# A change to a kernel

A Trainium2 kernel in Tile. Each change is traced through the code before it is run; then its result is given, and at the end why.

## The kernel

This version passes the check below.

~~~python
from contextlib import ExitStack
import concourse.bass as bass
import concourse.tile as tile
from concourse import mybir
from concourse.bass import ds, ts
from concourse.masks import make_identity
from concourse._compat import with_exitstack
F32 = mybir.dt.float32
F32R = mybir.dt.float32r
DRAM = bass.MemoryType.DRAM
AF = mybir.ActivationFunctionType
ALU = mybir.AluOpType
AX = mybir.AxisListType
PSUM = bass.MemoryType.PSUM
P = 128
NB = 512
EPS = 1e-5
NEG_INF = -1.0e9
@with_exitstack
def kernel_body(
    ctx: ExitStack,
    tc: tile.TileContext,
    x: bass.AP,
    conv_w: bass.AP,
    conv_b: bass.AP,
    wq: bass.AP,
    bq: bass.AP,
    wk: bass.AP,
    bk: bass.AP,
    wv: bass.AP,
    bv: bass.AP,
    wo: bass.AP,
    bo: bass.AP,
    proj_w: bass.AP,
    proj_b: bass.AP,
    weight_t: bass.AP,
    bias: bass.AP,
    gate_t: bass.AP,
    ics: bass.AP,
    ocs: bass.AP,
    out: bass.AP,
):
    nc = tc.nc
    T, D = x.shape
    E = ics.shape[0]
    W, HE = wq.shape
    DH = 64
    NT = T // P
    DC = D // P
    NW = conv_w.shape[0]
    WC = W // P
    NHP = HE // P
    NG = T // NB
    BPG = NB // P
    NH2 = D // NB
    QC = 32
    QSCALE = 1.0 / (DH**0.5)
    def pool(stack, name, bufs, **kw):
        return stack.enter_context(tc.tile_pool(name=name, bufs=bufs, reuse_waits="tile", **kw))
    const = pool(ctx, "const", 1)
    spill = pool(ctx, "spill", 1, space=DRAM)
    small = pool(ctx, "small", 4)
    banks = {n: pool(ctx, f"ps_{n}", 2, space=PSUM) for n in ("mm", "acc", "tr", "sm")}
    def bank(kind, shape, name):
        return banks[kind].tile(shape, F32, name=name, tag=kind)
    fw = pool(ctx, "fw", 1)
    sw = fw.tile([P, DC, D], F32R, name="sw")
    tables = fw.tile([8 * E, D], F32R, name="tables")
    hbias = fw.tile([P, D], F32, name="hbias")
    b1 = ctx.enter_context(ExitStack())
    cwp = pool(b1, "cwp", 6)
    up = pool(b1, "up", 1)
    vp05 = pool(b1, "vp05", 1)
    ring = b1.enter_context(ExitStack())
    xring = pool(ring, "xring", 6, side="right")
    xwp = pool(ring, "xwp", 3, side="right")
    vsp = pool(ring, "vsp", 1, side="right")
    xnp = pool(ring, "xnp", 2, side="right")
    x1 = {}
    def load_x(t):
        x1[t] = xring.tile([P, D], F32, name=f"x1_{t}", tag="x1")
        nc.sync.dma_start(out=x1[t], in_=x[ts(t, P), :])
    raws = []
    for n in range(DC):
        if n in (0, 2, 6):
            load_x(len(x1))
        raw = cwp.tile([P, D], F32, name=f"raw_{n}", tag="cw")
        nc.sync.dma_start(out=raw, in_=weight_t[ts(n, P), :])
        raws.append(raw)
    load_x(len(x1))
    def pin(ins):
        tc.keep_in_program_order(ins)
    ident = const.tile([P, P], F32, name="ident")
    make_identity(nc, ident)
    nhalf = const.tile([P, 1], F32, name="nhalf")
    nc.gpsimd.memset(nhalf, -0.5)
    gate_sb = const.tile([P, DC, QC], F32, name="gate_sb")
    nc.gpsimd.memset(gate_sb, 0.0)
    nc.scalar.dma_start(out=gate_sb[:, :, 0:E], in_=gate_t.rearrange("(c p) e -> p c e", p=P))
    fold = const.tile([P, E], F32, name="fold")
    lower = const.tile([8 * E, 1], F32, name="lower")
    sides = const.tile([8 * E, 1], F32, name="sides")
    def small_constants():
        nc.vector.tensor_copy(fold, ident[:, 0:E])
        for j in range(1, 4):
            nc.vector.tensor_tensor(fold, fold, ident[:, ds(j * QC, E)], ALU.add)
        half = ident[0 : 8 * E, 0 : 8 * E].rearrange("p (g h j) -> p g h j", g=2, h=2)[:, :, 1, :]
        nc.vector.tensor_reduce(lower, half, AX.XY, ALU.add)
        nc.vector.tensor_scalar(sides, lower, -2.0, 1.0, ALU.mult, ALU.add)
    def table_loads(tmp):
        raw = tmp.tile([8 * E, 2, D], F32, name="tables_raw", tag="y")[:, 0, :]
        for n, src in enumerate((ics, ocs)):
            nc.gpsimd.dma_start(
                out=raw[ts(n, 4 * E), :], in_=src.unsqueeze(0).broadcast_to([4, E, D])
            )
        return raw
    def table_terms(tmp, raw):
        upper = tmp.tile([8 * E, 2, D], F32R, name="tables_upper", tag="y")[:, 0, :]
        nc.scalar.copy(upper, raw)
        pin(nc.vector.tensor_scalar(raw, raw, lower, None, ALU.mult))
        nc.vector.scalar_tensor_tensor(tables, upper.bitcast(F32), sides, raw, ALU.mult, ALU.add)
    conv_b_sb = const.tile([P, NW], F32, name="conv_b_sb")
    bq_sb = const.tile([P, NHP], F32, name="bq_sb")
    bk_sb = const.tile([P, NHP], F32, name="bk_sb")
    bv_sb = const.tile([P, NHP], F32, name="bv_sb")
    bo_sb = const.tile([P, WC], F32, name="bo_sb")
    def normalize(dst, src, name, pinned=False):
        stats = small.tile([P, NH2, 6], F32, name=f"st_{name}", tag="stats")
        for h in range(NH2):
            ins = nc.vector.bn_stats(out=stats[:, h, :], in_=src[:, ts(h, NB)])
            if pinned:
                pin(ins)
        mv = small.tile([P, 2], F32, name=f"mv_{name}", tag="mv")
        nc.vector.bn_aggr(out=mv, in_=stats)
        rstd = small.tile([P, 1], F32, name=f"rs_{name}", tag="rstd")
        nc.vector.tensor_scalar(rstd, mv[:, 1:2], EPS, None, ALU.add)
        nc.gpsimd.tensor_tensor(rstd, rstd, nhalf, ALU.pow)
        nc.vector.tensor_scalar(dst, src, mv[:, 0:1], rstd, ALU.subtract, ALU.mult)
    class Ffn:
        def __init__(self, name, work, xnp, first, end, row, ahead, after):
            self.name, self.work, self.xnp, self.first, self.end = name, work, xnp, first, end
            self.row, self.ahead, self.after = row, ahead, after
            self.xns, self.xnTs, self.lgps, self.routs, self.rTs, self.oscs, self.ys = ({} for _ in range(7))
        def norm(self, t):
            self.ahead(t)
            xt = self.row(t)
            xn = self.xnp.tile([P, D], F32, name=f"xn_{self.name}_{t}", tag="xn")
            normalize(xn, xt, f"{self.name}_{t}", self.first < t < self.first + 5)
            nc.gpsimd.tensor_tensor(xt, xt, hbias, ALU.add)
            self.xns[t] = xn
        def transpose(self, t):
            xn = self.xns.pop(t)
            xnT = self.work.tile([P, DC, P], F32, name=f"xnT_{self.name}_{t}", tag="xnT", bufs=3)
            for h in range(DC // 4):
                tr = bank("tr", [P, 4, P], f"tr_{self.name}_{t}_{h}")
                for c in range(4):
                    nc.tensor.transpose(tr[:, c, :], xn[:, ts(4 * h + c, P)], ident)
                if h % 2 == 0:
                    nc.scalar.copy(xnT[:, 4 * h : 4 * h + 4, :], tr)
                else:
                    nc.vector.tensor_copy(xnT[:, 4 * h : 4 * h + 4, :], tr)
            self.xnTs[t] = xnT
        def gate(self, t):
            xnT = self.xnTs[t]
            lgp = bank("sm", [P, P], f"lgp_{self.name}_{t}")
            for c in range(DC):
                nc.tensor.matmul(
                    lgp[ts(c % 4, QC), :],
                    lhsT=gate_sb[:, c, :],
                    rhs=xnT[:, c, :],
                    start=(c < 4),
                    stop=(c >= DC - 4),
                )
            lgs = small.tile([P, P], F32, name=f"lgs_{self.name}_{t}", tag="lgs", bufs=2)
            nc.scalar.copy(lgs, lgp)
            self.lgps[t] = lgs
        def route(self, t):
            lg = bank("sm", [P, E], f"lg_{self.name}_{t}")
            nc.tensor.matmul(lg, lhsT=self.lgps.pop(t), rhs=fold, start=True, stop=True)
            nmax = small.tile([P, 1], F32, name=f"nm_{self.name}_{t}", tag="nmax")
            nc.vector.tensor_reduce(nmax, lg, AX.X, ALU.max, negate=True)
            rout = small.tile([P, E], F32, name=f"ro_{self.name}_{t}", tag="rout")
            rsum = small.tile([P, 1], F32, name=f"rsum_{self.name}_{t}", tag="rsum")
            nc.scalar.activation(rout, lg, AF.Exp, bias=nmax, accum_out=rsum)
            nc.vector.reciprocal(rsum, rsum)
            rhl = small.tile([P, 4, 2, E], F32R, name=f"rhl_{self.name}_{t}", tag="rhl")
            copies = rout.unsqueeze(1).broadcast_to([P, 4, E])
            nc.vector.tensor_scalar(rhl[:, :, 0, :], copies, rsum, None, ALU.mult)
            nc.vector.scalar_tensor_tensor(
                rhl[:, :, 1, :], copies, rsum, rhl[:, :, 0, :].bitcast(F32), ALU.mult, ALU.subtract
            )
            self.routs[t] = rhl
        def turn(self, t):
            rt = bank("sm", [8 * E, P], f"rt_{self.name}_{t}")
            nc.tensor.transpose(rt, self.routs.pop(t).bitcast(F32).rearrange("p a b e -> p (a b e)"), ident)
            rT = small.tile([8 * E, P], F32R, name=f"rT_{self.name}_{t}", tag="rT", bufs=2)
            nc.vector.tensor_copy(rT, rt)
            self.rTs[t] = rT
        def scale(self, t):
            xnT, rT = self.xnTs.pop(t), self.rTs[t]
            yhl = self.work.tile([P, 2, DC, P], F32R, name=f"y_{self.name}_{t}", tag="y")
            for h in range(DC // 4):
                sc = bank("tr", [P, 4, P], f"is_{self.name}_{t}_{h}")
                for c in range(4):
                    nc.tensor.matmul(
                        sc[:, c, :],
                        lhsT=tables[0 : 4 * E, ts(4 * h + c, P)],
                        rhs=rT[0 : 4 * E, :],
                        start=True,
                        stop=True,
                    )
                y = xnT[:, 4 * h : 4 * h + 4, :]
                nc.vector.tensor_tensor(y, y, sc, ALU.mult)
                yh, yl = (yhl[:, n, 4 * h : 4 * h + 4, :] for n in range(2))
                nc.scalar.copy(yh, y)
                nc.gpsimd.tensor_tensor(yl, y, yh.bitcast(F32), ALU.subtract)
            self.ys[t] = yhl
        def out_scale(self, t):
            rT = self.rTs.pop(t)
            osc = self.work.tile([P, D], F32, name=f"os_{self.name}_{t}", tag="osc")
            for h in range(NH2):
                po = bank("acc", [P, NB], f"po_{self.name}_{t}_{h}")
                nc.tensor.matmul(
                    po,
                    lhsT=rT[4 * E : 8 * E, :],
                    rhs=tables[4 * E : 8 * E, ts(h, NB)],
                    start=True,
                    stop=True,
                )
                nc.scalar.mul(osc[:, ts(h, NB)], po, 0.5)
            self.oscs[t] = osc
        def main(self, t, h):
            y, osc, xrow = self.ys[t], self.oscs[t], self.row(t)
            pm = bank("mm", [P, NB], f"pm_{self.name}_{t}_{h}")
            for c in range(DC):
                for n in range(2):
                    nc.tensor.matmul(
                        pm,
                        lhsT=y[:, n, c, :],
                        rhs=sw[:, c, ts(h, NB)],
                        start=(c == 0 and n == 0),
                        stop=(c == DC - 1 and n == 1),
                    )
            o, xt = osc[:, ts(h, NB)], xrow[:, ts(h, NB)]
            nc.vector.tensor_tensor(o, pm, o, ALU.mult)
            nc.vector.tensor_tensor(xt, xt, o, ALU.add)
            if h == NH2 - 1:
                del self.ys[t], self.oscs[t]
        def fill(self):
            a, b = self.first, min(self.first + 2, self.end)
            return [
                lambda: [self.norm(n) for n in range(a, b)],
                lambda: self.transpose(a),
                lambda: self.gate(a),
                lambda: (self.route(a), self.on(self.transpose, a + 1)),
                lambda: (self.turn(a), self.on(self.gate, a + 1)),
                lambda: (self.scale(a), self.out_scale(a)),
                lambda: (self.on(self.route, a + 1), self.on(self.norm, a + 2)),
            ]
        def on(self, stage, t, *more):
            if self.first <= t < self.end:
                stage(t, *more)
        def run(self):
            for t in range(self.first, self.end):
                self.on(self.norm, t + 3)
                self.on(self.turn, t + 1)
                self.on(self.transpose, t + 2)
                self.on(self.scale, t + 1)
                self.on(self.main, t, 0)
                self.on(self.gate, t + 2)
                self.on(self.out_scale, t + 1)
                self.on(self.after, t - 1)
                self.on(self.main, t, 1)
                self.on(self.route, t + 2)
    NK = 6
    SCALES = (1.0 / 4, -1.0 / 6, -1.0 / 6, 1.0 / 24, 1.0 / 24, 1.0)
    HALVES = 2
    TH = T // HALVES
    NQ = TH // 4
    QT = P // 4
    TPH = NT // HALVES
    v_dram = [spill.tile([P, NK, TPH, DC * QT], F32, name=f"v_{half}") for half in range(HALVES)]
    x2, xws, V = {}, {}, {}
    def next_x(t):
        if t not in x1:
            load_x(t)
    def window(t):
        if t not in xws:
            xws[t] = xwp.tile([P, DC, P + 2], F32, name=f"xw_{t}", tag="xw")
            if t == 0:
                nc.gpsimd.memset(xws[t][:, :, 0:1], 0.0)
            if t == NT - 1:
                nc.gpsimd.memset(xws[t][:, :, P + 1 : P + 2], 0.0)
        return xws[t]
    def transform(t):
        xw = xws.pop(t)
        d = [xw[:, :, j : j + 4 * (QT - 1) + 1 : 4] for j in range(NK)]
        vs = vsp.tile([P, NK, DC, QT], F32, name=f"vs_{t}", tag="vs")
        v = [vs[:, k, :, :] for k in range(NK)]
        a, b, c, e, f, h = (
            vsp.tile([P, DC, QT], F32, name=f"wt_{t}_{n}", tag=f"wt{n}") for n in range(6)
        )
        nc.gpsimd.tensor_tensor(c, d[4], d[2], ALU.subtract)
        nc.gpsimd.tensor_tensor(e, d[3], d[1], ALU.subtract)
        nc.gpsimd.tensor_tensor(f, d[0], d[2], ALU.subtract)
        nc.gpsimd.tensor_tensor(h, d[5], d[3], ALU.subtract)
        nc.vector.scalar_tensor_tensor(a, d[2], -4.0, d[4], ALU.mult, ALU.add)
        nc.vector.scalar_tensor_tensor(b, d[1], -4.0, d[3], ALU.mult, ALU.add)
        nc.vector.tensor_tensor(v[1], a, b, ALU.add)
        nc.vector.tensor_tensor(v[2], a, b, ALU.subtract)
        nc.vector.scalar_tensor_tensor(v[3], e, 2.0, c, ALU.mult, ALU.add)
        nc.vector.scalar_tensor_tensor(v[4], e, -2.0, c, ALU.mult, ALU.add)
        nc.vector.scalar_tensor_tensor(v[0], f, 4.0, c, ALU.mult, ALU.add)
        nc.vector.scalar_tensor_tensor(v[5], e, -4.0, h, ALU.mult, ALU.add)
        nc.sync.dma_start(
            out=v_dram[t // TPH][:, :, t % TPH, :], in_=vs.rearrange("p k c q -> p k (c q)")
        )
    def load_v(half, vp, ks):
        for k in ks:
            V[half, k] = vp.tile([P, TPH, DC, QT], F32, name=f"v_{half}_{k}", tag=f"v{k}")
            nc.sync.dma_start(out=V[half, k].rearrange("p t c q -> p t (c q)"), in_=v_dram[half][:, k])
    def norm_transpose(t):
        xn = xnp.tile([P, D], F32, name=f"x2n_{t}", tag="xn")
        x2[t] = spill.tile([P, D], F32, name=f"x2_{t}")
        nc.sync.dma_start(out=x2[t], in_=x1[t])
        normalize(xn, x1.pop(t), f"x2_{t}")
        xw = window(t)
        for h in range(DC // 4):
            tr = bank("tr", [P, 4, P], f"tr2_{t}_{h}")
            for c in range(4):
                nc.tensor.transpose(tr[:, c, :], xn[:, ts(4 * h + c, P)], ident)
            cs = slice(4 * h, 4 * h + 4)
            nc.scalar.copy(xw[:, cs, 1 : P + 1], tr)
            if t > 0:
                nc.vector.tensor_copy(xws[t - 1][:, cs, P + 1 : P + 2], tr[:, :, 0:1])
            if t + 1 < NT:
                nc.vector.tensor_copy(window(t + 1)[:, cs, 0:1], tr[:, :, P - 1 : P])
        if t > 0:
            transform(t - 1)
        if t == NT - 1:
            transform(t)
        if t == TPH:
            load_g(0, 0)
            load_v(0, vp05, (0, 5))
        if t == TPH + 1:
            load_g(0, 1)
            taps(0, 0, (1, 2))
            taps(0, 0, (3, 4))
    gs, us = {}, {}
    def load_g(half, w):
        for j in range(3):
            gs[half, w, j] = cwp.tile([P, DC, P], F32, name=f"g_{half}_{w}_{j}", tag="cw")
            nc.sync.dma_start(out=gs[half, w, j], in_=conv_w[w, :, j])
    qkv_dram = [[spill.tile([P, TH], F32, name=f"qkv_{half}_{w}") for w in range(NW)] for half in range(HALVES)]
    def taps(half, w, ks):
        g = [gs[half, w, j] for j in range(3)]
        u = us.setdefault((half, w), {})
        for k in ks:
            u[k] = up.tile([P, DC, P], F32, name=f"u_{half}_{w}_{k}", tag=f"u{k}")
        su = up.tile([P, DC, P], F32, name=f"su_{half}_{w}_{ks[0]}", tag="su")
        if ks[0] == 1:
            pin(nc.vector.tensor_tensor(su, g[0], g[2], ALU.add))
            nc.vector.tensor_tensor(u[1], su, g[1], ALU.add)
            nc.vector.tensor_tensor(u[2], su, g[1], ALU.subtract)
        else:
            nc.vector.scalar_tensor_tensor(su, g[2], 4.0, g[0], ALU.mult, ALU.add)
            nc.vector.scalar_tensor_tensor(u[3], g[1], 2.0, su, ALU.mult, ALU.add)
            nc.vector.scalar_tensor_tensor(u[4], g[1], -2.0, su, ALU.mult, ALU.add)
    PAIRS = ((0, 5), (1, 2), (3, 4))
    def conv(half, mp):
        order = [(w, i) for w in range(NW) for i in range(len(PAIRS))]
        if half == 0:
            order.insert(1, order.pop(len(PAIRS)))
        ms = {}
        for at, (w, i) in enumerate(order):
            m = ms.setdefault(w, {})
            acc = bank("mm" if at % 2 == 0 else "acc", [P, 2, NQ], f"cv_{half}_{w}_{i}")
            for n, k in enumerate(PAIRS[i]):
                uk = gs[half, w, 0 if k == 0 else 2] if i == 0 else us[half, w][k]
                for c in range(DC):
                    nc.tensor.matmul(
                        acc[:, n, :].rearrange("p (t q) -> p t q", q=QT),
                        lhsT=uk[:, c, :],
                        rhs=V[half, k][:, :, c, :],
                        start=(c == 0),
                        stop=(c == DC - 1),
                    )
            for n, k in enumerate(PAIRS[i]):
                m[k] = mp.tile([P, NQ], F32, name=f"m_{half}_{w}_{k}", tag=f"m{k}", bufs=2 if i == 0 else 1)
                if k == 1:
                    nc.scalar.activation(
                        m[k], acc[:, n, :], AF.Identity, bias=conv_b_sb[:, w : w + 1], scale=SCALES[k]
                    )
                else:
                    nc.scalar.mul(m[k], acc[:, n, :], SCALES[k])
            if i == len(PAIRS) - 1:
                if half + 1 < HALVES or w + 2 < NW:
                    load_g(half + (w + 2) // NW, (w + 2) % NW)
                ahead = divmod(half * NW + w + 1, NW)
                if ahead[0] < HALVES:
                    taps(*ahead, (1, 2))
                y = mp.tile([P, NQ, 4], F32, name=f"y4_{half}_{w}", tag="y4")
                pp, rr = (mp.tile([P, NQ], F32, name=f"c_{half}_{w}_{n}", tag=f"c{n}", bufs=1) for n in range(2))
                qq, ss = m[2], m[4]
                nc.vector.tensor_tensor(pp, m[1], m[2], ALU.add)
                nc.vector.tensor_tensor(qq, m[1], m[2], ALU.subtract)
                nc.vector.tensor_tensor(rr, m[3], m[4], ALU.add)
                nc.vector.tensor_tensor(ss, m[3], m[4], ALU.subtract)
                nc.vector.tensor_tensor(m[0], m[0], pp, ALU.add)
                nc.vector.tensor_tensor(y[:, :, 0], m[0], rr, ALU.add)
                nc.vector.scalar_tensor_tensor(y[:, :, 1], ss, 2.0, qq, ALU.mult, ALU.add)
                nc.vector.scalar_tensor_tensor(y[:, :, 2], rr, 4.0, pp, ALU.mult, ALU.add)
                nc.vector.tensor_tensor(m[5], m[5], qq, ALU.add)
                nc.vector.scalar_tensor_tensor(y[:, :, 3], ss, 8.0, m[5], ALU.mult, ALU.add)
                nc.sync.dma_start(out=qkv_dram[half][w], in_=y.rearrange("p q j -> p (q j)"))
                if ahead[0] < HALVES:
                    taps(*ahead, (3, 4))
    def sign(*chunks):
        for c in chunks:
            pin(nc.scalar.activation(sw[:, c, :], raws[c], AF.Sign))
    with ExitStack() as ph:
        work = pool(ph, "work1", 2, side="right")
        ffn = Ffn("f1", work, xnp, 0, NT, lambda t: x1[t], next_x, norm_transpose)
        raw = table_loads(ffn.work)
        nc.gpsimd.dma_start(out=hbias, in_=bias.broadcast_to([P, D]))
        parts = ffn.fill()
        small_constants()
        nc.gpsimd.tensor_scalar(hbias, hbias, 0.5, None, ALU.mult)
        parts[0]()
        sign(0, 1)
        for part, chunks in zip(parts[1:], ((2,), (3,), (4,), (5,), (6, 7), ())):
            part()
            if part is parts[1]:
                table_terms(ffn.work, raw)
            sign(*chunks)
        for dst, src in ((conv_b_sb, conv_b), (bq_sb, bq), (bk_sb, bk), (bv_sb, bv), (bo_sb, bo)):
            tc.keep_in_program_order(nc.gpsimd.dma_start(out=dst, in_=src))
        ffn.run()
    vp14 = pool(b1, "vp14", 1)
    load_v(0, vp14, (1, 2, 3, 4))
    norm_transpose(NT - 1)
    ring.close()
    mp = pool(b1, "mp", 2)
    conv(0, mp)
    load_v(1, vp05, (0, 5))
    load_v(1, vp14, (1, 2, 3, 4))
    b2 = ctx.enter_context(ExitStack())
    aw = pool(b2, "aw", 1, side="right")
    qkvp = pool(b2, "qkvp", 2, side="right")
    qkvs = {}
    def load_qkv(g):
        qkvs[g] = qkvp.tile([P, NW, NB], F32, name=f"qkv_{g}", tag="qkv")
        half, at = divmod(g * NB, TH)
        for w in range(NW):
            nc.sync.dma_start(out=qkvs[g][:, w, :], in_=qkv_dram[half][w][:, ds(at, NB)])
    def load_rows(pl, w_dram, name, n):
        w_sb = pl.tile([P, w_dram.shape[0] // P, n], F32, name=name)
        pin(nc.sync.dma_start(out=w_sb, in_=w_dram.rearrange("(c p) n -> p c n", p=P)))
        return w_sb
    load_qkv(0)
    wv_sb, wq_sb, wk_sb = (load_rows(aw, a, n, HE) for a, n in ((wv, "wv_sb"), (wq, "wq_sb"), (wk, "wk_sb")))
    conv(1, mp)
    b1.close()
    b3 = ctx.enter_context(ExitStack())
    f2 = ctx.enter_context(ExitStack())
    rring = pool(b3, "rring", 8)
    rows, x3 = {}, {}
    def load_rows2(t):
        rows[t] = rring.tile([P, D], F32, name=f"xf_{t}", tag="x")
        nc.sync.dma_start(out=rows[t], in_=x3[t])
    def store(t):
        nc.sync.dma_start(out=out[ts(t, P), :], in_=rows.pop(t))
    with ExitStack() as ph:
        ow = pool(ph, "ow", 1)
        ap2 = pool(ph, "ap2", 2)
        ap4 = pool(ph, "ap4", 4)
        load_qkv(1)
        wo_sb, pw_sb = load_rows(ow, wo, "wo_sb", W), load_rows(ow, proj_w, "pw_sb", D)
        projb_sb = ow.tile([P, D], F32, name="projb_sb")
        nc.sync.dma_start(out=projb_sb, in_=proj_b.broadcast_to([P, D]))
        PPV = NB // P
        steps = [(g, hp) for g in range(NG) for hp in range(NHP)]
        vhs, qks, prs, pTs, oTs, accs = {}, {}, {}, {}, {}, {}
        def stage_qkv(g, hp):
            if hp == 0 and g > 0 and g + 1 < NG:
                load_qkv(g + 1)
            if hp == 1:
                for t in range(g * BPG, (g + 1) * BPG):
                    rows[t] = rring.tile([P, D], F32, name=f"xr_{t}", tag="x")
                    nc.sync.dma_start(out=rows[t], in_=x2[t])
            if 3 <= hp < 3 + BPG:
                xt = rows[g * BPG + hp - 3]
                pin(nc.gpsimd.tensor_tensor(xt, xt, projb_sb, ALU.add))
            if hp % PPV == 0:
                half = hp // PPV
                vh = ap2.tile([P, BPG, NB], F32, name=f"vh_{g}_{half}", tag="vh")
                for b in range(BPG):
                    pv = bank("mm", [P, NB], f"pv_{g}_{half}_{b}")
                    for c in range(WC):
                        nc.tensor.matmul(
                            pv,
                            lhsT=qkvs[g][:, 2 * WC + c, ts(b, P)],
                            rhs=wv_sb[:, c, ts(half, NB)],
                            start=(c == 0),
                            stop=(c == WC - 1),
                        )
                    if b % 2 == 0:
                        nc.scalar.copy(vh[:, b, :], pv)
                    else:
                        nc.vector.tensor_copy(vh[:, b, :], pv)
                vhs[g, half] = vh
            got = []
            for n, (w_sb, first) in enumerate(((wq_sb, 0), (wk_sb, WC))):
                pq = bank("mm", [P, NB], f"pq_{g}_{hp}_{n}")
                for c in range(WC):
                    nc.tensor.matmul(
                        pq,
                        lhsT=w_sb[:, c, ts(hp, P)],
                        rhs=qkvs[g][:, first + c, :],
                        start=(c == 0),
                        stop=(c == WC - 1),
                    )
                h = ap2.tile([P, NB], F32, name=f"qk_{g}_{hp}_{n}", tag=f"qk{n}")
                if n == 0:
                    nc.vector.tensor_scalar(h, pq, bq_sb[:, hp : hp + 1], QSCALE, ALU.add, ALU.mult)
                else:
                    nc.vector.tensor_scalar(h, pq, bk_sb[:, hp : hp + 1], None, ALU.add)
                got.append(h)
            qks[g, hp] = got
        def stage_softmax(g, hp):
            qh, kh = qks.pop((g, hp))
            sc = [bank("tr", [P, BPG, P], f"sc_{g}_{hp}_{j}") for j in range(2)]
            for b in range(BPG):
                for j in range(2):
                    nc.tensor.matmul(
                        sc[j][:, b, :],
                        lhsT=qh[ts(j, DH), ts(b, P)],
                        rhs=kh[ts(j, DH), ts(b, P)],
                        start=True,
                        stop=True,
                    )
            prs[g, hp] = []
            for j in range(2):
                p = ap4.tile([P, BPG, P], F32, name=f"p_{g}_{hp}_{j}", tag="p")
                nc.scalar.copy(p, sc[j])
                nc.gpsimd.affine_select(
                    out=p,
                    in_=p,
                    pattern=[[0, BPG], [-1, P]],
                    compare_op=ALU.is_ge,
                    fill=NEG_INF,
                    base=0,
                    channel_multiplier=1,
                )
                nmax = small.tile([P, BPG], F32, name=f"anm_{g}_{hp}_{j}", tag="anmax")
                nc.vector.tensor_reduce(nmax, p, AX.X, ALU.max, negate=True)
                asum = small.tile([P, BPG], F32, name=f"asum_{g}_{hp}_{j}", tag="asum")
                for b in range(BPG):
                    nc.scalar.activation(
                        p[:, b, :],
                        p[:, b, :],
                        AF.Exp,
                        bias=nmax[:, b : b + 1],
                        accum_out=asum[:, b : b + 1],
                    )
                nc.vector.reciprocal(asum, asum)
                nc.vector.tensor_tensor(p, p, asum.unsqueeze(2).broadcast_to([P, BPG, P]), ALU.mult)
                prs[g, hp].append(p)
        def stage_transpose(g, hp):
            pTs[g, hp] = []
            for j, p in enumerate(prs.pop((g, hp))):
                pt = bank("sm", [P, BPG, P], f"pt_{g}_{hp}_{j}")
                for b in range(BPG):
                    nc.tensor.transpose(pt[:, b, :], p[:, b, :], ident)
                pT = ap4.tile([P, BPG, P], F32, name=f"pT_{g}_{hp}_{j}", tag="pT")
                if j == 0:
                    nc.scalar.copy(pT, pt)
                else:
                    nc.vector.tensor_copy(pT, pt)
                pTs[g, hp].append(pT)
        def stage_values(g, hp):
            pT, vh = pTs.pop((g, hp)), vhs[g, hp // PPV]
            po = bank("sm", [P, BPG, P], f"ao_{g}_{hp}")
            for b in range(BPG):
                for j in range(2):
                    nc.tensor.matmul(
                        po[ts(j, DH), b, :],
                        lhsT=vh[:, b, ds((hp % PPV) * P + j * DH, DH)],
                        rhs=pT[j][:, b, :],
                        start=True,
                        stop=True,
                    )
            oT = ap2.tile([P, BPG, P], F32, name=f"oT_{g}_{hp}", tag="oT")
            nc.vector.tensor_scalar(oT, po, bv_sb[:, hp : hp + 1], None, ALU.add)
            oTs[g, hp] = oT
        def stage_wo(g, hp):
            oT = oTs.pop((g, hp)).rearrange("p b q -> p (b q)")
            if hp == 0:
                accs[g] = [bank("acc", [P, NB], f"acc_{g}_{m}") for m in range(WC)]
            for m in range(WC):
                nc.tensor.matmul(
                    accs[g][m],
                    lhsT=wo_sb[:, hp, ts(m, P)],
                    rhs=oT,
                    start=(hp == 0),
                    stop=(hp == NHP - 1),
                )
            if hp == NHP - 1:
                o2T = ap2.tile([P, WC, NB], F32, name=f"o2T_{g}", tag="o2T", bufs=1)
                for m in range(WC):
                    nc.scalar.activation(o2T[:, m, :], accs[g][m], AF.Identity, bias=bo_sb[:, m : m + 1])
                accs[g] = o2T
        def stage_proj(g):
            o2T = accs.pop(g)
            for b in range(BPG):
                for h in range(NH2):
                    pp = bank("mm", [P, NB], f"pp_{g}_{b}_{h}")
                    for m in range(WC):
                        nc.tensor.matmul(
                            pp,
                            lhsT=o2T[:, m, ts(b, P)],
                            rhs=pw_sb[:, m, ts(h, NB)],
                            start=(m == 0),
                            stop=(m == WC - 1),
                        )
                    xt = rows[g * BPG + b][:, ts(h, NB)]
                    nc.vector.tensor_tensor(xt, pp, xt, ALU.add)
                t = g * BPG + b
                x3[t] = spill.tile([P, D], F32, name=f"x3_{t}")
                nc.sync.dma_start(out=x3[t], in_=rows.pop(t))
        stages = (stage_qkv, stage_softmax, stage_transpose, stage_values, stage_wo)
        ended, parts = None, []
        for i in range(len(steps) + len(stages)):
            for n, stage in enumerate(stages):
                if 0 <= i - n < len(steps):
                    stage(*steps[i - n])
                if n == 0 and i == len(steps) - 1:
                    b2.close()
                    work = pool(f2, "work2", 2, side="right")
                    ffn = Ffn("f2", work, work, 0, NT, lambda t: rows[t], load_rows2, store)
                    parts = ffn.fill()
                if n == 1 and ended is not None:
                    stage_proj(ended)
                    ended = None
                if n in (1, 3) and i >= len(steps) and parts:
                    parts.pop(0)()
            last = i - (len(stages) - 1)
            if 0 <= last < len(steps) and steps[last][1] == NHP - 1:
                ended = steps[last][0]
    for part in parts:
        part()
    ffn.run()
    store(NT - 1)
    f2.close()
    b3.close()
def kernel(**inputs):
    import numpy as _np
    import concourse.bacc as _bacc
    import concourse.tile as _tile
    from concourse import mybir as _mybir
    from concourse.bass_utils import run_bass_kernel_spmd as _run
    i = {
        n.replace("L0_attn_", "").replace("L0_ffn_", ""): _np.asarray(v) for n, v in inputs.items()
    }
    def columns(b):
        return b.reshape(-1, P).T
    d, w3 = i["conv_w"].shape[1:]
    w = i["wq"].shape[0]
    laid = {
        "x": i["inputs"].reshape(-1, d),
        "conv_w": i["conv_w"].reshape(3, d // P, P, w3 // P, P).transpose(3, 2, 0, 1, 4),
        "conv_b": columns(i["conv_b"]),
        "wq": i["wq"].reshape(w, -1),
        "bq": columns(i["bq"]),
        "wk": i["wk"].reshape(w, -1),
        "bk": columns(i["bk"]),
        "wv": i["wv"].reshape(w, -1),
        "bv": columns(i["bv"]),
        "wo": i["wo"].reshape(-1, w),
        "bo": columns(i["bo"]),
        "proj_w": i["proj_w"],
        "proj_b": i["proj_b"].reshape(1, d),
        "weight_t": i["weight"].T,
        "bias": i["bias"].reshape(1, d),
        "gate_t": i["gate_w"].T,
        "ics": i["in_channel_scale"],
        "ocs": i["out_channel_scale"],
    }
    nc = _bacc.Bacc("TRN2", target_bir_lowering=False, num_devices=1)
    arrays, args = {}, []
    for name, a in laid.items():
        a = _np.ascontiguousarray(a)
        arrays[f"in_{name}_dram"] = a
        args.append(
            nc.dram_tensor(f"in_{name}_dram", a.shape, _mybir.dt.from_np(a.dtype), kind="ExternalInput").ap()
        )
    args.append(nc.dram_tensor("out_0_dram", laid["x"].shape, _mybir.dt.float32, kind="ExternalOutput").ap())
    with _tile.TileContext(nc) as tc:
        kernel_body(tc, *args)
    r = _run(nc, [arrays], core_ids=[0])
    return r.results[0]["out_0_dram"].reshape(i["inputs"].shape)
~~~

## The check

Each version is built for the chip and then run in the instruction-level simulator with its race detector on. The run must end, and the outputs must be finite and agree with the reference within bounds. A version can fail by a data race, a semaphore race, a deadlock, NaN or inf, wrong values, a read of memory that it has not written, or a refusal by the build. The simulator fills memory that was never written with NaN and refuses most reads of bytes that still belong to an earlier tile. Tile gives a tile its slot at its first write; tiles of one tag take their slots in the order in which the code first writes them, while other ready work may be reordered; a deadlock over slots is found when the kernel is built.

## Change 1, to the kernel above

~~~diff
--- before.py
+++ after.py
@@ -71,10 +71,12 @@
     cwp = pool(b1, "cwp", 6)
     up = pool(b1, "up", 1)
     vp05 = pool(b1, "vp05", 1)
+    tf = b1.enter_context(ExitStack())
+    xlp = pool(tf, "xlp", 1, side="right")
+    vsp = pool(tf, "vsp", 1, side="right")
     ring = b1.enter_context(ExitStack())
     xring = pool(ring, "xring", 6, side="right")
     xwp = pool(ring, "xwp", 3, side="right")
-    vsp = pool(ring, "vsp", 1, side="right")
     xnp = pool(ring, "xnp", 2, side="right")
     x1 = {}
     def load_x(t):
@@ -135,11 +137,13 @@
         rstd = small.tile([P, 1], F32, name=f"rs_{name}", tag="rstd")
         nc.vector.tensor_scalar(rstd, mv[:, 1:2], EPS, None, ALU.add)
         nc.gpsimd.tensor_tensor(rstd, rstd, nhalf, ALU.pow)
-        nc.vector.tensor_scalar(dst, src, mv[:, 0:1], rstd, ALU.subtract, ALU.mult)
+        shift = small.tile([P, 1], F32, name=f"sh_{name}", tag="shift")
+        nc.gpsimd.tensor_scalar(shift, mv[:, 0:1], rstd, -1.0, ALU.mult, ALU.mult)
+        nc.scalar.activation(dst, src, AF.Identity, bias=shift, scale=rstd)
     class Ffn:
-        def __init__(self, name, work, xnp, first, end, row, ahead, after):
+        def __init__(self, name, work, xnp, first, end, row, ahead, after, beside):
             self.name, self.work, self.xnp, self.first, self.end = name, work, xnp, first, end
-            self.row, self.ahead, self.after = row, ahead, after
+            self.row, self.ahead, self.after, self.beside = row, ahead, after, beside
             self.xns, self.xnTs, self.lgps, self.routs, self.rTs, self.oscs, self.ys = ({} for _ in range(7))
         def norm(self, t):
             self.ahead(t)
@@ -155,10 +159,7 @@
                 tr = bank("tr", [P, 4, P], f"tr_{self.name}_{t}_{h}")
                 for c in range(4):
                     nc.tensor.transpose(tr[:, c, :], xn[:, ts(4 * h + c, P)], ident)
-                if h % 2 == 0:
-                    nc.scalar.copy(xnT[:, 4 * h : 4 * h + 4, :], tr)
-                else:
-                    nc.vector.tensor_copy(xnT[:, 4 * h : 4 * h + 4, :], tr)
+                nc.scalar.copy(xnT[:, 4 * h : 4 * h + 4, :], tr)
             self.xnTs[t] = xnT
         def gate(self, t):
             xnT = self.xnTs[t]
@@ -272,6 +273,7 @@
                 self.on(self.after, t - 1)
                 self.on(self.main, t, 1)
                 self.on(self.route, t + 2)
+                self.beside(t)
     NK = 6
     SCALES = (1.0 / 4, -1.0 / 6, -1.0 / 6, 1.0 / 24, 1.0 / 24, 1.0)
     HALVES = 2
@@ -279,46 +281,23 @@
     NQ = TH // 4
     QT = P // 4
     TPH = NT // HALVES
+    ROW = QT + 1
+    LEFT, RIGHT = 3 * ROW - 1, QT
+    win_dram = [spill.tile([P, DC, 4 * ROW], F32, name=f"win_{t}") for t in range(NT)]
     v_dram = [spill.tile([P, NK, TPH, DC * QT], F32, name=f"v_{half}") for half in range(HALVES)]
-    x2, xws, V = {}, {}, {}
+    x2, xws, xls, V = {}, {}, {}, {}
     def next_x(t):
         if t not in x1:
             load_x(t)
     def window(t):
         if t not in xws:
-            xws[t] = xwp.tile([P, DC, P + 2], F32, name=f"xw_{t}", tag="xw")
+            xws[t] = xwp.tile([P, DC, 4 * ROW], F32, name=f"xw_{t}", tag="xw")
+            nc.gpsimd.memset(xws[t][:, :, 2 * ROW - 1 :: 2 * ROW], 0.0)
             if t == 0:
-                nc.gpsimd.memset(xws[t][:, :, 0:1], 0.0)
+                nc.gpsimd.memset(xws[t][:, :, LEFT : LEFT + 1], 0.0)
             if t == NT - 1:
-                nc.gpsimd.memset(xws[t][:, :, P + 1 : P + 2], 0.0)
+                nc.gpsimd.memset(xws[t][:, :, RIGHT : RIGHT + 1], 0.0)
         return xws[t]
-    def transform(t):
-        xw = xws.pop(t)
-        d = [xw[:, :, j : j + 4 * (QT - 1) + 1 : 4] for j in range(NK)]
-        vs = vsp.tile([P, NK, DC, QT], F32, name=f"vs_{t}", tag="vs")
-        v = [vs[:, k, :, :] for k in range(NK)]
-        a, b, c, e, f, h = (
-            vsp.tile([P, DC, QT], F32, name=f"wt_{t}_{n}", tag=f"wt{n}") for n in range(6)
-        )
-        nc.gpsimd.tensor_tensor(c, d[4], d[2], ALU.subtract)
-        nc.gpsimd.tensor_tensor(e, d[3], d[1], ALU.subtract)
-        nc.gpsimd.tensor_tensor(f, d[0], d[2], ALU.subtract)
-        nc.gpsimd.tensor_tensor(h, d[5], d[3], ALU.subtract)
-        nc.vector.scalar_tensor_tensor(a, d[2], -4.0, d[4], ALU.mult, ALU.add)
-        nc.vector.scalar_tensor_tensor(b, d[1], -4.0, d[3], ALU.mult, ALU.add)
-        nc.vector.tensor_tensor(v[1], a, b, ALU.add)
-        nc.vector.tensor_tensor(v[2], a, b, ALU.subtract)
-        nc.vector.scalar_tensor_tensor(v[3], e, 2.0, c, ALU.mult, ALU.add)
-        nc.vector.scalar_tensor_tensor(v[4], e, -2.0, c, ALU.mult, ALU.add)
-        nc.vector.scalar_tensor_tensor(v[0], f, 4.0, c, ALU.mult, ALU.add)
-        nc.vector.scalar_tensor_tensor(v[5], e, -4.0, h, ALU.mult, ALU.add)
-        nc.sync.dma_start(
-            out=v_dram[t // TPH][:, :, t % TPH, :], in_=vs.rearrange("p k c q -> p k (c q)")
-        )
-    def load_v(half, vp, ks):
-        for k in ks:
-            V[half, k] = vp.tile([P, TPH, DC, QT], F32, name=f"v_{half}_{k}", tag=f"v{k}")
-            nc.sync.dma_start(out=V[half, k].rearrange("p t c q -> p t (c q)"), in_=v_dram[half][:, k])
     def norm_transpose(t):
         xn = xnp.tile([P, D], F32, name=f"x2n_{t}", tag="xn")
         x2[t] = spill.tile([P, D], F32, name=f"x2_{t}")
@@ -329,23 +308,58 @@
             tr = bank("tr", [P, 4, P], f"tr2_{t}_{h}")
             for c in range(4):
                 nc.tensor.transpose(tr[:, c, :], xn[:, ts(4 * h + c, P)], ident)
-            cs = slice(4 * h, 4 * h + 4)
-            nc.scalar.copy(xw[:, cs, 1 : P + 1], tr)
-            if t > 0:
-                nc.vector.tensor_copy(xws[t - 1][:, cs, P + 1 : P + 2], tr[:, :, 0:1])
-            if t + 1 < NT:
-                nc.vector.tensor_copy(window(t + 1)[:, cs, 0:1], tr[:, :, P - 1 : P])
+            rows4 = xw[:, 4 * h : 4 * h + 4, :].rearrange("p c (k q) -> p c k q", q=ROW)
+            nc.scalar.copy(rows4[:, :, :, 0:QT], tr.rearrange("p c (q k) -> p c k q", k=4))
         if t > 0:
-            transform(t - 1)
-        if t == NT - 1:
-            transform(t)
-        if t == TPH:
+            nc.gpsimd.tensor_copy(xws[t - 1][:, :, RIGHT : RIGHT + 1], xw[:, :, 0:1])
+            nc.sync.dma_start(out=win_dram[t - 1], in_=xws.pop(t - 1))
+        if t + 1 < NT:
+            nc.gpsimd.tensor_copy(window(t + 1)[:, :, LEFT : LEFT + 1], xw[:, :, LEFT + QT : LEFT + ROW])
+        else:
+            nc.sync.dma_start(out=win_dram[t], in_=xws.pop(t))
+    def load_window(t):
+        xls[t] = xlp.tile([P, DC, 4 * ROW], F32, name=f"xl_{t}", tag="xl")
+        nc.sync.dma_start(out=xls[t], in_=win_dram[t])
+    def transform(n):
+        t, second = divmod(n, 2)
+        if not second:
+            load_window(t)
+            vs = vsp.tile([P, NK, DC, QT], F32, name=f"vs_{t}", tag="vs")
+            xls[t] = xls[t], vs
+        xl, vs = xls[t]
+        d = [xl[:, :, ds(at, QT)] for at in (LEFT, 0, ROW, 2 * ROW, LEFT + 1, 1)]
+        v = [vs[:, k, :, :] for k in range(NK)]
+        tmp = vsp.tile([P, DC, QT], F32, name=f"vt_{n}", tag="vt")
+        if not second:
+            nc.vector.scalar_tensor_tensor(v[1], d[2], -4.0, d[4], ALU.mult, ALU.add)
+            nc.vector.scalar_tensor_tensor(tmp, d[1], -4.0, d[3], ALU.mult, ALU.add)
+            nc.vector.tensor_tensor(v[2], v[1], tmp, ALU.subtract)
+            nc.vector.tensor_tensor(v[1], v[1], tmp, ALU.add)
+            nc.vector.tensor_tensor(v[3], d[4], d[2], ALU.subtract)
+            nc.vector.tensor_tensor(v[0], d[0], d[2], ALU.subtract)
+        else:
+            nc.vector.scalar_tensor_tensor(v[0], v[0], 4.0, v[3], ALU.mult, ALU.add)
+            nc.vector.tensor_tensor(tmp, d[3], d[1], ALU.subtract)
+            nc.vector.scalar_tensor_tensor(v[4], tmp, -2.0, v[3], ALU.mult, ALU.add)
+            nc.vector.scalar_tensor_tensor(v[3], tmp, 2.0, v[3], ALU.mult, ALU.add)
+            nc.vector.tensor_tensor(v[5], d[5], d[3], ALU.subtract)
+            nc.vector.scalar_tensor_tensor(v[5], tmp, -4.0, v[5], ALU.mult, ALU.add)
+            nc.sync.dma_start(
+                out=v_dram[t // TPH][:, :, t % TPH, :], in_=vs.rearrange("p k c q -> p k (c q)")
+            )
+    def beside(t):
+        for n in range(2 * TPH):
+            if t == 3 + n * 12 // (2 * TPH):
+                transform(n)
+        if t == NT - 3:
             load_g(0, 0)
+            load_g(0, 1)
+        if t == NT - 2:
             load_v(0, vp05, (0, 5))
-        if t == TPH + 1:
-            load_g(0, 1)
-            taps(0, 0, (1, 2))
-            taps(0, 0, (3, 4))
+    def load_v(half, vp, ks):
+        for k in ks:
+            V[half, k] = vp.tile([P, TPH, DC, QT], F32, name=f"v_{half}_{k}", tag=f"v{k}")
+            nc.sync.dma_start(out=V[half, k].rearrange("p t c q -> p t (c q)"), in_=v_dram[half][:, k])
     gs, us = {}, {}
     def load_g(half, w):
         for j in range(3):
@@ -415,12 +429,14 @@
                 nc.sync.dma_start(out=qkv_dram[half][w], in_=y.rearrange("p q j -> p (q j)"))
                 if ahead[0] < HALVES:
                     taps(*ahead, (3, 4))
+            if half == 0 and at < 2 * TPH:
+                transform(2 * TPH + at)
     def sign(*chunks):
         for c in chunks:
             pin(nc.scalar.activation(sw[:, c, :], raws[c], AF.Sign))
     with ExitStack() as ph:
         work = pool(ph, "work1", 2, side="right")
-        ffn = Ffn("f1", work, xnp, 0, NT, lambda t: x1[t], next_x, norm_transpose)
+        ffn = Ffn("f1", work, xnp, 0, NT, lambda t: x1[t], next_x, norm_transpose, beside)
         raw = table_loads(ffn.work)
         nc.gpsimd.dma_start(out=hbias, in_=bias.broadcast_to([P, D]))
         parts = ffn.fill()
@@ -438,10 +454,13 @@
         ffn.run()
     vp14 = pool(b1, "vp14", 1)
     load_v(0, vp14, (1, 2, 3, 4))
+    taps(0, 0, (1, 2))
     norm_transpose(NT - 1)
+    taps(0, 0, (3, 4))
     ring.close()
     mp = pool(b1, "mp", 2)
     conv(0, mp)
+    tf.close()
     load_v(1, vp05, (0, 5))
     load_v(1, vp14, (1, 2, 3, 4))
     b2 = ctx.enter_context(ExitStack())
@@ -637,7 +656,7 @@
                 if n == 0 and i == len(steps) - 1:
                     b2.close()
                     work = pool(f2, "work2", 2, side="right")
-                    ffn = Ffn("f2", work, work, 0, NT, lambda t: rows[t], load_rows2, store)
+                    ffn = Ffn("f2", work, work, 0, NT, lambda t: rows[t], load_rows2, store, lambda t: None)
                     parts = ffn.fill()
                 if n == 1 and ended is not None:
                     stage_proj(ended)
~~~

### Trace

1. Hunks in order.
- Pools: `tf` holds `xlp` and `vsp` (bufs 1, right side), opened before `ring`.
- `normalize`: new `shift` tile by GpSimd `tensor_scalar`; output by ScalarE `activation`.
- `Ffn`: `beside` hook; all `tr` evacuations in `transpose` go to ScalarE.
- `win_dram`, `ROW`, `LEFT`, `RIGHT`; tag `xw` becomes `[P, DC, 4*ROW]`, with new memsets.
- `norm_transpose`: permuted copy, GpSimd halo copies, spill to `win_dram`.
- `load_window`, two-part `transform(n)` (tags `xl`, `vs`, `vt`), and `beside` (`load_g`, `load_v`).
- `conv(0)` calls `transform(2*TPH+at)`; `taps(0,0,…)` moves after `ffn.run()`; `tf.close()`; f2 gets an empty hook.

2. Sizes. The input shapes are not printed. `sign` covers chunks 0 to 7, so DC=8 and D=1024. The two `acc` banks give WC at most 2; with WC=2 the reads of `2*WC+c` need NW=6. `acc` is `[P,2,NQ]` in one bank, so NQ is at most 256 and T at most 2048. The trace takes T=2048, NT=16, TPH=8, QT=32, ROW=33, LEFT=98, RIGHT=32.

3. `normalize`. `shift = mean*rstd*(-1)`, and the activation computes `rstd*x + shift`, which equals `(x-mean)*rstd`. `mv`, `rstd` and `shift` are fp32 `[P,1]` SBUF tiles, so GpSimd touches no PSUM. The Trainium skill, "ScalarE: Activation LUTs", states that scale and bias may be per-partition pointer operands. `shift` follows the `pow` on the GpSimd queue. Both work partition by partition, so no core reads another core's partitions, and Tile tracks the dependency on `rstd`. The Trainium skill does not say which scalar forms the GpSimd `tensor_scalar` accepts; `rstd` as a pointer beside the immediate -1.0 is a residual build risk. In `norm`, `xt += hbias` must now wait for the ScalarE read of `xt`, a write-after-read that Tile tracks on the tile.

4. Window layout. `tr` rearranged as `(q k) -> k q` gives token 4q+k. It lands at column 33k+q for q<32. The copy fills 0–31, 33–64, 66–97 and 99–130. The columns left over are 32, 65, 98 and 131.
- The slice `65::66` memsets 65 and 131.
- Column 98 is memset for t=0; otherwise `norm_transpose(t-1)` writes it.
- Column 32 is memset for t=15; otherwise `norm_transpose(t+1)` writes it.
All 132 columns are written before `win_dram[t]` is stored, so the whole-tile DMA reads no unwritten byte.

5. Halo values. The right halo takes `xw[:, :, 0:1]`, token 0 of the next tile. The left halo takes `LEFT+QT : LEFT+ROW`, which is 130:131. Column 130 is k=3, q=31, token 127. Both sources are now SBUF, so GpSimd may read them. The removed VectorE copies read `tr`; with them gone only ScalarE reads that bank after the transposes.

6. Do the `d` slices match? The old `d[j][q]` was token 4q+j-1.
- d0 starts at 98: the halo, then 99+(q-1), token 4q-1.
- d1 at 0 is token 4q; d2 at 33 is 4q+1; d3 at 66 is 4q+2; d4 at 99 is 4q+3.
- d5 at 1 is token 4q+4; q=31 reads column 32, the right halo.
All six agree with the old indexing.

7. The arithmetic. First part: v1 holds a = d4-4d2, and tmp holds b = d3-4d1. Then v2 = a-b is taken before v1 = a+b. v3 holds c = d4-d2, and v0 holds f = d0-d2. Second part: v0 = 4f+c, tmp = e = d3-d1, and v4 = c-2e is taken before v3 = c+2e overwrites c. Finally v5 = (d5-d3)-4e. These are the six old formulas. In-place operands overlap exactly and all start at partition 0.

8. `xw` slots, bufs 3. `norm_transpose(t)` holds windows t-1, t and t+1. Window t+1 reuses the slot of t-2, whose spill was issued in `norm_transpose(t-1)`. At t=0 windows 0 and 1 are created; at t=2 window 3 takes the slot of window 0; at t=15 windows 14 and 15 are both stored. Three slots suffice.

9. Is `win_dram[w]` written before `load_window(w)`? `after(t-1)` runs in trip t, so `win_dram[w]` is stored in trip w+2. `beside` fires n at trip 3+floor(12n/16): n=0,1 at 3; n=2 at 4; n=4 at 6; n=6 at 7; n=8 at 9; n=10 at 10; n=12 at 12; n=14 at 13; n=15 at 14. Windows 0 to 7 are loaded at trips 3, 4, 6, 7, 9, 10, 12, 13 and stored at trips 2 to 9. The closest case is window 1, stored at trip 3 and loaded at trip 4. All of `v_dram[0]` is stored by `transform(15)` in trip 14; the loop over n precedes `load_v(0, vp05, (0, 5))` under `t == NT - 2`, so the last slab is traced before the load.

10. Second half. `order` has 18 entries, so `at` 0 to 15 gives n=16 to 31, windows 8 to 15. `win_dram[14]` and `[15]` are stored in `norm_transpose(15)`, ahead of `conv(0)`. `v_dram[1]` is complete before `load_v(1, …)`. With WC=1 there would be only 9 entries, but `tf` then would not cover the half, and the `at < 2 * TPH` bound fits the 18-entry case.

11. Slot cycles. `xl` and `vs` of window w are last read in part 2w+1, which is traced before part 2w+2 writes the next ones. Each `vt` is consumed within its call. The six `cw` slots held `raws`, whose `sign` readers precede the run; `load_g(0,0)` and `load_g(0,1)` at trip 13 take all six. `taps(0,0,…)` now runs after the loop but before `conv(0)` reads `us[0,0]`. `su` and `u1` to `u4` are first written in code order. `load_g(0,2)` waits on readers of g(0,0), all traced earlier, so no cycle forms.

12. Pool order and space. On the right side `tf` opens before `ring`; `ring.close()` precedes `tf.close()`, and `aw` and `qkvp` open after. During f1 the old `vsp` held 6144 + 6×1024 = 12288 bytes per partition. The new one holds 6144 + 1024, and `xlp` adds 4224, total 11392. `xwp` grows by 3×64 bytes, so the net falls by 704. During `conv(0)` these 11392 bytes now stay live, while `ring` has freed 24576 + 12672 + 8192 = 45440 and `work1` is closed. `mp` adds about 18 KiB and `vp14` 32 KiB. `vp14` already coexisted with the whole ring, so the new peak is ring-phase minus 45440 plus about 18432, which is lower.

13. Weighing. No fault follows from the printed lines. The riskiest new access is the full-tile spill and reload of `xw`, closed by the memset `[2 * ROW - 1 :: 2 * ROW]` and the two halo copies. Next is the early `load_v(0, vp05, …)`, closed by `transform(15)` falling in the same trip before it. A refusal of the GpSimd `tensor_scalar` form or of the permuted PSUM read remains possible but is not shown. The version is expected to pass.

Verdict before the run: it passes the check (chance of passing: 80 in 100).

### Result

The version passed the check. It also gave the right result on a Trainium2 chip.

## Why change 1 passed

A near version read memory that it had not written, or went out of bounds:

~~~text
RuntimeError: Attempt to read data for sbuf tensor xw_0_559 (id: 94) accessed memory that's partially uninitialized
~~~

From that version to this one:

~~~diff
--- before.py
+++ after.py
@@ -293,4 +293,5 @@
         if t not in xws:
             xws[t] = xwp.tile([P, DC, 4 * ROW], F32, name=f"xw_{t}", tag="xw")
+            nc.gpsimd.memset(xws[t][:, :, 2 * ROW - 1 :: 2 * ROW], 0.0)
             if t == 0:
                 nc.gpsimd.memset(xws[t][:, :, LEFT : LEFT + 1], 0.0)
@@ -309,9 +310,5 @@
                 nc.tensor.transpose(tr[:, c, :], xn[:, ts(4 * h + c, P)], ident)
             rows4 = xw[:, 4 * h : 4 * h + 4, :].rearrange("p c (k q) -> p c k q", q=ROW)
-            nc.scalar.copy(rows4[:, :, 0:3, 0:QT], tr.rearrange("p c (q k) -> p c k q", k=4)[:, :, 0:3, :])
-            nc.scalar.copy(
-                xw[:, 4 * h : 4 * h + 4, LEFT + 1 : LEFT + ROW],
-                tr.rearrange("p c (q k) -> p c k q", k=4)[:, :, 3, :],
-            )
+            nc.scalar.copy(rows4[:, :, :, 0:QT], tr.rearrange("p c (q k) -> p c k q", k=4))
         if t > 0:
             nc.gpsimd.tensor_copy(xws[t - 1][:, :, RIGHT : RIGHT + 1], xw[:, :, 0:1])
~~~

The riskiest new access is the whole-tile spill `nc.sync.dma_start(out=win_dram[t - 1], in_=xws.pop(t - 1))`, which reads all `4 * ROW` columns of `xw`. With `QT` = 32 and `ROW` = 33 that is 132 columns. The ScalarE copy `rows4[:, :, :, 0:QT]` fills 0–31, 33–64, 66–97 and 99–130. The halo copies and edge memsets fill `RIGHT` = 32 and `LEFT` = 98. Columns 65 and 131 are padding that no `d` slice uses. Their only writer is `nc.gpsimd.memset(xws[t][:, :, 2 * ROW - 1 :: 2 * ROW], 0.0)`.

The near version lacked that line, and its message names a read of `xw_0_559` as partially uninitialized. The message does not name the instruction. By elimination it is the spill of window 0, since the only other read of that tile, the halo copy from column 130, is covered. The second difference is inert: the two copies wrote 0–31, 33–64, 66–97 and `LEFT + 1 : LEFT + ROW` = 99–130, the same columns as the single copy.

The rule comes from the check: a version can fail by a read of unwritten memory, and here a DMA's read fails even for bytes that are never used. On a chip the padding would likely carry stale bytes harmlessly; no chip run of the near version is shown. The unchanged kernel had no padding and read `xw` only through the slices in `transform`.

The trace in hindsight. The forecast was right. Step 4 decided it: it counted the left-over columns 32, 65, 98 and 131 and gave each a writer before the spill, the memset `65::66` among them. The near version's message confirms that this was the real risk. Three slips do not touch the verdict. Step 3 calls `mv` a `[P,1]` tile, but it is `[P, 2]` and is read as `mv[:, 0:1]`. Step 9 names window 1 as the closest case, but window 0, stored at trip 2 and loaded at trip 3, is as close. Step 12's net of 704 bytes leaves out the four small slots of the new tag `shift`. Step 2 inferred T=2048, NW=6 and WC=2 from constants, since the input shapes are not printed; steps 9, 10 and 12 rest on that inference, and step 10's dismissal of WC=1 was a guess. The build and the chip run settle the doubts left in steps 3 and 13: the GpSimd `tensor_scalar` with pointer `rstd` beside -1.0, and the permuted PSUM read.

To carry over. When a change gives a tile padding columns and then moves the whole tile by DMA, list every column and name its writer before that DMA, including columns that no compute slice reads.
